# Computing the reciprocal standard deviation on GpSimd, with its semaphores, for all batches but the last

A Trainium2 kernel in raw Bass, reviewed for correctness before it was run.

## The reference

~~~python
import numpy as np
import jax
import jax.numpy as jnp
def _softmax(x, axis=-1):
    return jax.nn.softmax(x, axis=axis)
def _gelu(x):
    return jax.nn.gelu(x, approximate=True)
def _silu(x):
    return jax.nn.silu(x)
def _sigmoid(x):
    return jax.nn.sigmoid(x)
def _layernorm(x, axis=-1, eps=1e-05):
    m = jnp.mean(x, axis=axis, keepdims=True)
    v = jnp.var(x, axis=axis, keepdims=True)
    return (x - m) / jnp.sqrt(v + eps)
def _scatter_add(tgt, idx, src, axis=0):
    return tgt.at[idx].add(src)
def _segment_sum(src, seg, n):
    return jax.ops.segment_sum(src, seg, n)
kernel_name = 'mk_cond_seq_d1_seqx_r2_a484a7'
def setup_inputs(seed: int=0):
    np.random.seed(seed)
    _w = jnp.asarray
    def _rec_inputs():
        import jax
        import jax.numpy as jnp
        _rk = jax.random.key(seed)
        x = -7.109e-05 + 0.9999 * jax.random.normal(jax.random.fold_in(_rk, 1), (16, 512, 512), jnp.float32)
        _lenS = 512 - jax.random.randint(jax.random.fold_in(_rk, 7), (16,), 0, max(1, 512 // 4) + 1, jnp.int32)
        _lenS2 = 512 - jax.random.randint(jax.random.fold_in(_rk, 8), (16,), 0, max(1, 512 // 4) + 1, jnp.int32)
        itok_B_0_2 = jax.random.randint(jax.random.fold_in(_rk, 11), (16,), 0, 3, jnp.int32)
        return (x, itok_B_0_2)
    x, itok_B_0_2 = _rec_inputs()
    def _L0_cond_setup():
        import jax, jax.numpy as jnp
        import numpy as np
        H = 512
        EPS = 1e-05
        def _gelu(x):
            return jax.nn.gelu(x, approximate=False)
        key = jax.random.key(seed)
        ks = jax.random.split(key, 16)
        s = 1.0 / np.sqrt(H)
        inp = {'x': jax.random.normal(ks[0], (64, 512, H), dtype=jnp.float32), 'condition': jax.random.randint(ks[1], (64,), 0, 3), 'w1_nr': jax.random.normal(ks[2], (H, H), dtype=jnp.float32) * s, 'b1_nr': jnp.zeros((H,), dtype=jnp.float32), 'w2_nr': jax.random.normal(ks[3], (H, H), dtype=jnp.float32) * s, 'b2_nr': jnp.zeros((H,), dtype=jnp.float32), 'w1_tsr': jax.random.normal(ks[4], (H, H), dtype=jnp.float32) * s, 'b1_tsr': jnp.zeros((H,), dtype=jnp.float32), 'w2_tsr': jax.random.normal(ks[5], (H, H), dtype=jnp.float32) * s, 'b2_tsr': jnp.zeros((H,), dtype=jnp.float32), 'w1_sr': jax.random.normal(ks[6], (H, 2 * H), dtype=jnp.float32) * s, 'b1_sr': jnp.zeros((2 * H,), dtype=jnp.float32), 'w2_sr': jax.random.normal(ks[7], (2 * H, H), dtype=jnp.float32) * (1.0 / np.sqrt(2 * H)), 'b2_sr': jnp.zeros((H,), dtype=jnp.float32), 'w3_sr': jax.random.normal(ks[8], (H, H), dtype=jnp.float32) * s, 'b3_sr': jnp.zeros((H,), dtype=jnp.float32), 'gamma': jnp.ones((H,), dtype=jnp.float32), 'beta': jnp.zeros((H,), dtype=jnp.float32)}
        return inp
    _L0_cond_all = _L0_cond_setup()
    _L0_cond_in = {k: v for k, v in _L0_cond_all.items() if k in ('w1_nr', 'b1_nr', 'w2_nr', 'b2_nr', 'w1_tsr', 'b1_tsr', 'w2_tsr', 'b2_tsr', 'w1_sr', 'b1_sr', 'w2_sr', 'b2_sr', 'w3_sr', 'b3_sr', 'gamma', 'beta')}
    del _L0_cond_all
    return {'x': x, 'itok_B_0_2': itok_B_0_2, 'L0_cond_w1_nr': _L0_cond_in['w1_nr'], 'L0_cond_b1_nr': _L0_cond_in['b1_nr'], 'L0_cond_w2_nr': _L0_cond_in['w2_nr'], 'L0_cond_b2_nr': _L0_cond_in['b2_nr'], 'L0_cond_w1_tsr': _L0_cond_in['w1_tsr'], 'L0_cond_b1_tsr': _L0_cond_in['b1_tsr'], 'L0_cond_w2_tsr': _L0_cond_in['w2_tsr'], 'L0_cond_b2_tsr': _L0_cond_in['b2_tsr'], 'L0_cond_w1_sr': _L0_cond_in['w1_sr'], 'L0_cond_b1_sr': _L0_cond_in['b1_sr'], 'L0_cond_w2_sr': _L0_cond_in['w2_sr'], 'L0_cond_b2_sr': _L0_cond_in['b2_sr'], 'L0_cond_w3_sr': _L0_cond_in['w3_sr'], 'L0_cond_b3_sr': _L0_cond_in['b3_sr'], 'L0_cond_gamma': _L0_cond_in['gamma'], 'L0_cond_beta': _L0_cond_in['beta']}
def reference(x, itok_B_0_2, L0_cond_w1_nr, L0_cond_b1_nr, L0_cond_w2_nr, L0_cond_b2_nr, L0_cond_w1_tsr, L0_cond_b1_tsr, L0_cond_w2_tsr, L0_cond_b2_tsr, L0_cond_w1_sr, L0_cond_b1_sr, L0_cond_w2_sr, L0_cond_b2_sr, L0_cond_w3_sr, L0_cond_b3_sr, L0_cond_gamma, L0_cond_beta):
    import jax
    import jax.numpy as jnp
    def _L0_cond_ref(x, condition, w1_nr, b1_nr, w2_nr, b2_nr, w1_tsr, b1_tsr, w2_tsr, b2_tsr, w1_sr, b1_sr, w2_sr, b2_sr, w3_sr, b3_sr, gamma, beta):
        import jax, jax.numpy as jnp
        import numpy as np
        H = 512
        EPS = 1e-05
        def _gelu(x):
            return jax.nn.gelu(x, approximate=False)
        out_nr = _gelu(jnp.einsum('bth,hk->btk', x, w1_nr) + b1_nr)
        out_nr = jnp.einsum('bth,hk->btk', out_nr, w2_nr) + b2_nr
        out_tsr = _gelu(jnp.einsum('bth,hk->btk', x, w1_tsr) + b1_tsr)
        out_tsr = jnp.einsum('bth,hk->btk', out_tsr, w2_tsr) + b2_tsr
        h = _gelu(jnp.einsum('bth,hk->btk', x, w1_sr) + b1_sr)
        h = _gelu(jnp.einsum('bth,hk->btk', h, w2_sr) + b2_sr)
        out_sr = jnp.einsum('bth,hk->btk', h, w3_sr) + b3_sr
        c = condition[:, None, None]
        out = jnp.where(c == 0, out_nr, jnp.where(c == 1, out_tsr, jnp.where(c == 2, out_sr, jnp.zeros_like(x))))
        y = x + out
        mu = jnp.mean(y, axis=-1, keepdims=True)
        var = jnp.mean((y - mu) ** 2, axis=-1, keepdims=True)
        return (y - mu) * jax.lax.rsqrt(var + EPS) * gamma + beta
    x = _L0_cond_ref(x, itok_B_0_2, L0_cond_w1_nr, L0_cond_b1_nr, L0_cond_w2_nr, L0_cond_b2_nr, L0_cond_w1_tsr, L0_cond_b1_tsr, L0_cond_w2_tsr, L0_cond_b2_tsr, L0_cond_w1_sr, L0_cond_b1_sr, L0_cond_w2_sr, L0_cond_b2_sr, L0_cond_w3_sr, L0_cond_b3_sr, L0_cond_gamma, L0_cond_beta)
    return x
_drawn_inputs = setup_inputs
def setup_inputs(seed=0):
    import zlib
    import numpy as np
    out = dict(_drawn_inputs(seed))
    spreads = {'L0_cond_b1_nr': (0.0, 0.1),
     'L0_cond_b2_nr': (0.0, 0.1),
     'L0_cond_b1_tsr': (0.0, 0.332),
     'L0_cond_b2_tsr': (0.0, 0.1),
     'L0_cond_b1_sr': (0.0, 0.319),
     'L0_cond_b2_sr': (0.0, 0.1),
     'L0_cond_b3_sr': (0.0, 0.1),
     'L0_cond_gamma': (1.0, 0.2),
     'L0_cond_beta': (0.0, 0.1)}
    factors = {}
    for name, (base, spread) in spreads.items():
        noise = np.random.default_rng([zlib.crc32(name.encode()), seed]).standard_normal(out[name].shape)
        drawn = base * np.exp(spread * noise) if base else spread * noise
        out[name] = jnp.asarray(drawn.astype(out[name].dtype))
    for name, factor in factors.items():
        out[name] = (out[name] * factor).astype(out[name].dtype)
    return out
~~~

## The kernel before

This version passed the check below.

~~~python
from contextlib import ExitStack
import concourse.bass as bass
from concourse import mybir
P = 128
NBATCH = 16
T = 512
H = 512
HC = H // P
TT = T // P
EPS = 1e-5
NR, TSR, SR, NONE = 0, 1, 2, 3
W1, W2, W3 = {NR: 0, SR: 8, TSR: 28}, {NR: 4, SR: 16, TSR: 32}, {SR: 24}
N_WCHUNK = 36
PAIRS = {"nr": (0, 4), "sr1": (4, 4), "sr2": (8, 4), "sr3": (12, 2), "tsr": (14, 4)}
B1, B2 = {NR: 0, TSR: 4, SR: 8}, {SR: 16}
N_BCOL = 20
R_GAMMA, R_BETA, N_ROW = 3, 4, 5
POOL_FIRST = [("sr1", 0), ("sr1", 1)]
POOL_SR = [("sr2", 0), ("sr1", 2), ("sr1", 3), ("sr2", 1), ("sr2", 2), ("sr2", 3), ("sr3", 0), ("sr3", 1)]
POOL_TSR = [("tsr", n) for n in range(4)]
POOL_ALL = POOL_SR + POOL_TSR
ORDER = ([(0, 0), (0, 1), (1, 0), (1, 1), (2, 0), (3, 0), (2, 1), (3, 1)] +
         [(j, t) for t in (2, 3) for j in range(4)])
ORDER_SR = [(j, t) for j in range(2) for t in range(TT)] + [(j, t) for t in range(TT) for j in (2, 3)]
FINISHED_BY_OTHERS_END = 3
N_WARM, N_WARM_SHORT = 9, 14
def conditional_mlp(nc, x, x_t, cond, weights, bias_cols, rows, out):
    fp32, fp32r, i32 = mybir.dt.float32, mybir.dt.float32r, mybir.dt.int32
    ALU, ACT = mybir.AluOpType, mybir.ActivationFunctionType
    ctx = ExitStack()
    with ctx:
        def sb(name, shape, dt=fp32):
            return ctx.enter_context(nc.sbuf_tensor(name, shape, dt))
        def sem(name):
            return ctx.enter_context(nc.semaphore(name))
        w_place = (nc.sbuf_base + 31) // 32 * 32
        sb("w_slab", [P, N_WCHUNK, H])
        w_raw = nc.alloc_sbuf_tensor_at("w_raw", [P, N_WCHUNK, H], fp32, offset=w_place)
        w_lo = nc.alloc_sbuf_tensor_at("w_lo", [P, N_WCHUNK, H], fp32r, offset=w_place)
        w_hi = sb("w_hi", [P, N_WCHUNK, H], fp32r)
        stage = sb("stage", [P, 2, 2, T])
        x_hi = sb("x_hi", [P, HC, T], fp32r)
        x_lo = sb("x_lo", [P, HC, T], fp32r)
        g_hi = sb("g_hi", [P, 4, T], fp32r)
        g_lo = sb("g_lo", [P, 4, T], fp32r)
        y = sb("y", [P, TT, H])
        row = sb("row", [P, N_ROW, H])
        bcol = sb("bcol", [P, N_BCOL])
        cond_sb = sb("cond_sb", [1, NBATCH + 1], i32)
        bn = sb("bn", [P, TT, 6])
        mv = sb("mv", [P, TT, 2])
        var_eps = sb("var_eps", [P, TT])
        rstd = sb("rstd", [P, TT])
        power = sb("power", [P, TT])
        unused = sb("unused", [1, 1])
        bank = [ctx.enter_context(nc.psum_tensor(f"bank{i}", [P, 512], fp32)) for i in range(8)]
        g_hi32 = g_hi[:, :, :].bitcast(fp32)
        ones = nc.const_aps.tensor(1.0, [P, 512], mybir.dt.bfloat16)
        x_hi32 = x_hi[:, :, :].bitcast(fp32)
        w_hi32 = w_hi[:, :, :].bitcast(fp32)
        s_cond, s_pad = sem("s_cond"), sem("s_pad")
        s_const = sem("s_const")
        s_rows = sem("s_rows")
        s_power = sem("s_power")
        s_x_piece = [sem(f"s_x_piece{c}") for c in range(2)]
        s_w_piece = [sem(f"s_w_piece{c}") for c in range(2)]
        s_loaded = {(g, n): sem(f"s_loaded_{g}_{n}") for g, (_, count) in PAIRS.items()
                    for n in range(1 if g == "nr" else 0, count)}
        s_full = [sem(f"s_full{f}") for f in range(2)]
        s_stage = [sem(f"s_stage{f}") for f in range(2)]
        s_hi = sem("s_hi")
        s_first, s_first_w, s_nr = sem("s_first"), sem("s_first_w"), sem("s_nr")
        s_split = {g: sem(f"s_split_{g}") for g in ("sr1", "sr2", "sr3", "tsr")}
        s_x01, s_x23 = sem("s_x01"), sem("s_x23")
        s_h, s_g, s_gs = sem("s_h"), sem("s_g"), sem("s_gs")
        s_y, s_acc = sem("s_y"), sem("s_acc")
        s_row = [sem(f"s_x_row{t}") for t in range(TT)]
        s_xb, s_ev, s_bn, s_mv = sem("s_xb"), sem("s_ev"), sem("s_bn"), sem("s_mv")
        s_moments, s_var = sem("s_moments"), sem("s_var")
        s_own = sem("s_own")
        s_rstd, s_rstd_end = sem("s_rstd"), sem("s_rstd_end")
        s_v, s_v_end = sem("s_v"), sem("s_v_end")
        s_n = sem("s_n")
        s_fin, s_fin_end = sem("s_fin"), sem("s_fin_end")
        s_out = [sem(f"s_out{t}") for t in range(TT)]
        def take(eng, s, n=1):
            eng.wait_ge(s, n)
            eng.sem_inc(s, -n)
        def dispatch(eng, c, body):
            with eng.If_cmp(c, NR, "IS_EQ"):
                body(NR)
            with eng.Else():
                with eng.If_cmp(c, SR, "IS_EQ"):
                    body(SR)
                with eng.Else():
                    with eng.If_cmp(c, TSR, "IS_EQ"):
                        body(TSR)
                    with eng.Else():
                        body(NONE)
        def first_condition(eng):
            eng.wait_ge(s_cond, 16)
            eng.wait_ge(s_pad, 1)
            c = eng.alloc_register(f"condition_{eng.engine.name}")
            eng.reg_load(c, cond_sb[0:1, 0:1])
            return c
        def batch(eng, c, b, step):
            def read_next():
                nxt = cond_sb[0:1, b + 1:b + 2] if isinstance(b, int) else cond_sb[0:1, bass.ds(b + 1, 1)]
                eng.reg_load(c, nxt)
            dispatch(eng, c, lambda kind: step(kind, read_next))
        def n_hidden(kind):
            return {NR: 4, TSR: 4, SR: 8, NONE: 0}[kind]
        def hidden_bank(kind, j):
            if kind != SR:
                return j
            return (3, 2)[j] if j < 2 else 4 + (j - 2) % 4
        def pair(item):
            group, n = item
            first = 2 * (PAIRS[group][0] + n)
            return slice(first, first + 2)
        block = ctx.enter_context(nc.Block())
        @block.sync
        def _(eng):
            x_rows = x.rearrange("b (p c) h -> b p c h", c=TT)
            out_rows = out.rearrange("b (p c) h -> b p c h", c=TT)
            x_halves = x_t.rearrange("b f p n -> (b f) p n")
            def load_pair(item):
                group, n = item
                eng.dma_start(w_raw[:, pair(item), :], weights[PAIRS[group][0] + n].rearrange("p (c n) -> p c n", c=2)
                              ).then_inc(s_loaded[item], 16)
            def tile_of(dram, b, t):
                return dram[bass.ds(b, 1), :, t, :].rearrange("a p h -> p (a h)")
            def store(b, t, finished=s_fin):
                take(eng, finished)
                eng.dma_start(tile_of(out_rows, b, t), y[:, t, :]).then_inc(s_out[t], 16)
            def load_row(b, t):
                eng.dma_start(y[:, t, :], tile_of(x_rows, b, t)).then_inc(s_row[t], 16)
            def load_x(half, f):
                eng.dma_start(stage[:, f, :, :], half.rearrange("p (c n) -> p c n", c=2)).then_inc(s_full[f], 16)
            for c in range(2):
                n = slice(c * T, c * T + T)
                eng.dma_start(stage[:, 0, c, :], x_halves[0][:, n]).then_inc(s_x_piece[c], 16)
                eng.dma_start(w_raw[:, c, :], weights[0][:, n]).then_inc(s_w_piece[c], 16)
            load_x(x_halves[1], 1)
            load_pair(("nr", 1))
            eng.dma_start(bcol[:, :], bias_cols).then_inc(s_const, 16)
            for item in [("nr", 2), ("nr", 3)] + POOL_FIRST:
                load_pair(item)
            eng.dma_start(row[:, :, :].rearrange("p r h -> p (r h)"), rows.rearrange("r h -> (r h)").partition_broadcast(P)
                          ).then_inc(s_rows, 16)
            for f in range(2):
                take(eng, s_stage[f])
                load_x(x_halves[2 + f], f)
            for t in range(TT):
                load_row(0, t)
            landed = POOL_FIRST + POOL_ALL
            for item in POOL_ALL:
                eng.wait_ge(s_loaded[landed[landed.index(item) - 2]], 16)
                load_pair(item)
            def step(b, last=False):
                if not last:
                    for f in range(2):
                        take(eng, s_stage[f])
                        load_x(x_halves[bass.ds(b * 2 + (2 + f), 1), :, :].rearrange("a p n -> p (a n)"), f)
                def reload(t):
                    take(eng, s_out[t], 16)
                    load_row(b, t)
                for t in range(TT):
                    store(b - 1, t)
                    if t >= 2:
                        reload(t - 2)
                reload(2)
                reload(3)
            with eng.Fori(1, NBATCH - 1) as b:
                step(b)
            step(NBATCH - 1, True)
            for t in range(TT):
                store(NBATCH - 1, t, s_fin if t < FINISHED_BY_OTHERS_END else s_fin_end)
            for t in range(TT):
                take(eng, s_out[t], 16)
        @block.tensor
        def _(eng):
            def product(dst, a_hi, a_lo, b_hi, b_lo, first, final):
                eng.matmul(dst, a_hi, b_hi, start=first, stop=False)
                eng.matmul(dst, a_hi, b_lo, start=False, stop=False)
                return eng.matmul(dst, a_lo, b_hi, start=False, stop=final)
            def layer1(kind, j):
                dst, n = bank[hidden_bank(kind, j)][:, :], bass.ts(j % HC, P)
                for c in range(HC):
                    w = W1[kind] + HC * (j // HC) + c
                    sums = product(dst, w_hi[:, w, n], w_lo[:, w, n], x_hi[:, c, :], x_lo[:, c, :], c == 0, c == HC - 1)
                sums.then_inc(s_h, 1)
            def layer2_sr(j, i):
                w, n = W2[SR] + j, bass.ts(i, P)
                return product(bank[i][:, :], w_hi[:, w, n], w_lo[:, w, n], g_hi[:, j % 4, :], g_lo[:, j % 4, :], j == 0, j == 7)
            def last_layer(w, order, claim):
                seen = 0
                for j, t in order:
                    if j == seen:
                        take(eng, s_gs)
                        seen += 1
                    if claim and j == 0:
                        take(eng, s_acc)
                    n = bass.ts(t, P)
                    sums = product(bank[4 + t][:, :], g_hi[:, j, n], g_lo[:, j, n], w_hi[:, w + j, :], w_lo[:, w + j, :],
                                   j == 0, j == HC - 1)
                    if j == HC - 1:
                        sums.then_inc(s_y, 1)
            def x_taken(f):
                eng.sem_inc(s_stage[f], 1)
            def part(j, c, which):
                dst, n, w = bank[j][:, :], bass.ts(j, P), W1[NR] + c
                a, b = (w_lo if which == 2 else w_hi), (x_lo if which == 1 else x_hi)
                return eng.matmul(dst, a[:, w, n], b[:, c, :], start=c == 0 and which == 0, stop=c == HC - 1 and which == 2)
            def step(kind, read_next):
                if kind == NR:
                    take(eng, s_x01, 1)
                    for c in range(2):
                        eng.wait_ge(s_first, c + 1)
                        eng.wait_ge(s_first_w, c + 1)
                        for which in range(3):
                            if which == 1:
                                if c == 0:
                                    eng.wait_ge(s_nr, 1)
                                else:
                                    take(eng, s_x01, 1)
                                    x_taken(0)
                            if which == 2:
                                eng.wait_ge(s_nr, 2 + c)
                            for j in range(HC):
                                part(j, c, which)
                        if c == 0:
                            read_next()
                    take(eng, s_x23, 1)
                    for c in (2, 3):
                        if c == 3:
                            take(eng, s_x23, 1)
                            x_taken(1)
                        eng.wait_ge(s_first, 3 + c)
                        if c == 2:
                            eng.wait_ge(s_nr, 4)
                        for j in range(2):
                            part(j, c, 0)
                            part(j, c, 1)
                        eng.wait_ge(s_nr, 3 + c)
                        for j in range(2):
                            sums = part(j, c, 2)
                            if c == 3:
                                sums.then_inc(s_h, 1)
                    for j in (2, 3):
                        for c in (2, 3):
                            for which in range(3):
                                sums = part(j, c, which)
                        sums.then_inc(s_h, 1)
                    eng.wait_ge(s_nr, 8)
                    last_layer(W2[kind], ORDER, claim=True)
                    return
                take(eng, s_x01, 2)
                x_taken(0)
                take(eng, s_x23, 2)
                x_taken(1)
                if kind == NONE:
                    read_next()
                    return
                if kind == TSR:
                    eng.wait_ge(s_split["tsr"], 4)
                    for j in range(HC):
                        layer1(kind, j)
                        if j == 0:
                            read_next()
                    last_layer(W2[kind], ORDER, claim=True)
                    return
                eng.wait_ge(s_split["sr1"], 2)
                for j in range(4):
                    if j >= 2:
                        take(eng, s_acc)
                    layer1(kind, j)
                    if j == 0:
                        read_next()
                for first in (0, 2, 4):
                    eng.wait_ge(s_split["sr2"], first // 2 + 1)
                    for j in (first, first + 1):
                        if j != 1:
                            take(eng, s_gs)
                        for i in range(HC):
                            if j == 0 and i == 2:
                                take(eng, s_gs)
                            layer2_sr(j, i)
                    if first < 4:
                        for j in (first + 4, first + 5):
                            if j < 6:
                                take(eng, s_acc)
                            eng.wait_ge(s_split["sr1"], 4)
                            layer1(kind, j)
                eng.wait_ge(s_split["sr2"], 4)
                take(eng, s_gs, 2)
                for i in range(HC):
                    layer2_sr(6, i)
                    layer2_sr(7, i).then_inc(s_h, 1)
                eng.wait_ge(s_split["sr3"], 2)
                last_layer(W3[SR], ORDER_SR, claim=False)
            for _ in range(N_WARM):
                eng.matmul(bank[7][:, :], ones[:, 0:P], ones, start=True, stop=True)
            for _ in range(N_WARM_SHORT):
                eng.matmul(bank[7][:, 0:P], ones[:, 0:P], ones[:, 0:P], start=True, stop=True)
            eng.sem_inc(s_acc, 4)
            eng.sem_inc(s_x01, 1)
            eng.sem_inc(s_x23, 1)
            cond_of = first_condition(eng)
            def kinds(b):
                def read_next():
                    eng.reg_load(cond_of, cond_sb[0:1, bass.ds(b + 1, 1)])
                def body(kind):
                    with nc.body(f"tensor_kind_{kind}", valid_engines=[eng.engine]):
                        ahead = eng.mark_branch_hint_location()
                        step(kind, read_next)
                        eng.br("tensor_kinds_end").branch_hint(ahead)
                def test(kind, otherwise):
                    eng.br_cmp(cond_of, kind, on_true=f"tensor_kind_{kind}", on_false=otherwise, comp_op="IS_EQ")
                test(NR, "tensor_not_nr")
                body(NR)
                with nc.body("tensor_not_nr", valid_engines=[eng.engine]):
                    test(SR, "tensor_not_sr")
                body(SR)
                with nc.body("tensor_not_sr", valid_engines=[eng.engine]):
                    test(TSR, f"tensor_kind_{NONE}")
                body(TSR)
                body(NONE)
                nc.switch_bb("tensor_kinds_end")
            with eng.Fori(0, NBATCH) as b:
                kinds(b)
        @block.scalar
        def _(eng):
            def gelu(psum, slot, col, landed=1):
                if landed:
                    take(eng, s_h, landed)
                b = bcol[:, col:col + 1]
                eng.activation(g_hi[:, slot, :], psum, ACT.Gelu, bias=b)
                eng.activation(psum, psum, ACT.Gelu, bias=b).then_inc(s_g, 1)
            def split_x(f):
                take(eng, s_full[f], 16)
                eng.copy(x_hi[:, 2 * f:2 * f + 2, :], stage[:, f, :, :]).then_inc(s_hi, 1)
            def body(kind, read_next, last):
                read_next()
                for j in range(n_hidden(kind)):
                    gelu(bank[hidden_bank(kind, j)][:, :], j % 4, B1[kind] + j)
                if kind == SR:
                    for i in range(HC):
                        gelu(bank[i][:, :], i, B2[SR] + i, (1, 1, 2, 0)[i])
                if not last:
                    split_x(0)
                    split_x(1)
                for t in range(FINISHED_BY_OTHERS_END if last else TT):
                    take(eng, s_v)
                    if kind != NONE:
                        eng.sem_inc(s_acc, 1)
                    take(eng, s_rstd)
                    eng.activation(y[:, t, :], y[:, t, :], ACT.Copy, scale=rstd[:, t:t + 1]).then_inc(s_n, 1)
            eng.dma_start(cond_sb[:, 0:NBATCH], cond.rearrange("(a b) -> a b", a=1)).then_inc(s_cond, 16)
            eng.wait_ge(s_power, 1)
            eng.activation(unused[0:1, :], power[0:1, 0:1], ACT.Gelu)
            def hi(dst, src, landed):
                eng.wait_ge(landed, 16)
                eng.copy(dst, src).then_inc(s_first, 1)
            for c in range(2):
                hi(x_hi[:, c, :], stage[:, 0, c, :], s_x_piece[c])
            for c in (2, 3):
                hi(x_hi[:, c, :], stage[:, 1, c - 2, :], s_full[1])
            eng.sem_inc(s_full[1], -16)
            for c in (2, 3):
                hi(w_hi[:, c, :], w_raw[:, c, :], s_loaded["nr", 1])
            for n in (2, 3):
                hi(w_hi[:, pair(("nr", n)), :], w_raw[:, pair(("nr", n)), :], s_loaded["nr", n])
            eng.wait_ge(s_const, 16)
            cond_of = first_condition(eng)
            with eng.Fori(0, NBATCH - 1) as b:
                batch(eng, cond_of, b, lambda kind, read_next: body(kind, read_next, False))
            batch(eng, cond_of, NBATCH - 1, lambda kind, read_next: body(kind, read_next, True))
        @block.vector
        def _(eng):
            def lo_chunk(psum, slot):
                take(eng, s_g)
                eng.tensor_tensor(g_lo[:, slot, :], psum, g_hi32[:, slot, :], ALU.subtract).then_inc(s_gs, 1)
            def split_x(f, done, n):
                c = slice(2 * f, 2 * f + 2)
                take(eng, s_hi)
                eng.tensor_tensor(x_lo[:, c, :], stage[:, f, :, :], x_hi32[:, c, :], ALU.subtract).then_inc(done, n)
            def made_in(kind, t):
                return y[:, t, :] if kind == NONE else bank[4 + t][:, :]
            def residual(kind, t):
                take(eng, s_xb)
                if kind != NONE:
                    take(eng, s_y)
                    eng.tensor_tensor(bank[4 + t][:, :], bank[4 + t][:, :], y[:, t, :], ALU.add).then_inc(s_ev, 1)
            def stats(kind, t):
                if kind != NONE:
                    take(eng, s_ev)
                eng.bn_stats(bn[:, t, :], made_in(kind, t)).then_inc(s_bn, 1)
            def moments(kind, t):
                take(eng, s_bn)
                eng.bn_aggr(mv[:, t, :], bn[:, t, :]).then_inc(s_mv, 1)
            def centre(kind, t, done=s_v):
                eng.scalar_tensor_tensor(out=y[:, t, :], in0=made_in(kind, t), scalar=mv[:, t, 0:1], in1=row[:, R_GAMMA, :],
                                         op0=ALU.subtract, op1=ALU.mult).then_inc(done, 1)
            def variance(t):
                take(eng, s_mv)
                eng.tensor_scalar(var_eps[:, t:t + 1], mv[:, t:t + 1, 1], EPS, None, ALU.add).then_inc(s_var, 1)
            def finish(kind, t):
                take(eng, s_v_end)
                take(eng, s_rstd_end)
                eng.scalar_tensor_tensor(out=y[:, t, :], in0=y[:, t, :], scalar=rstd[:, t:t + 1], in1=row[:, R_BETA, :],
                                         op0=ALU.mult, op1=ALU.add).then_inc(s_fin_end, 1)
            def hidden(kind):
                for j in range(n_hidden(kind)):
                    lo_chunk(bank[hidden_bank(kind, j)][:, :], j % 4)
                if kind == SR:
                    for i in range(HC):
                        lo_chunk(bank[i][:, :], i)
            def body(kind, read_next):
                read_next()
                hidden(kind)
                split_x(0, s_x01, 2)
                split_x(1, s_x23, 2)
                eng.wait_ge(s_rows, 16)
                for t in range(0, TT, 2):
                    residual(kind, t)
                    residual(kind, t + 1)
                    stats(kind, t)
                    stats(kind, t + 1)
                    moments(kind, t)
                    moments(kind, t + 1)
                    take(eng, s_mv, 2)
                    eng.sem_inc(s_moments, 2)
                    centre(kind, t)
                    centre(kind, t + 1)
            def body_end(kind, read_next):
                hidden(kind)
                residual(kind, 0)
                stats(kind, 0)
                residual(kind, 1)
                moments(kind, 0)
                stats(kind, 1)
                variance(0)
                centre(kind, 0)
                moments(kind, 1)
                residual(kind, 2)
                variance(1)
                centre(kind, 1)
                stats(kind, 2)
                moments(kind, 2)
                variance(2)
                centre(kind, 2)
                residual(kind, 3)
                stats(kind, 3)
                moments(kind, 3)
                variance(3)
                centre(kind, 3, s_v_end)
                finish(kind, 3)
            eng.memset(cond_sb[0:1, NBATCH:NBATCH + 1], 0).then_inc(s_pad, 1)
            def lo(dst, raw, hi32, n_first, done):
                if n_first:
                    eng.wait_ge(s_first, n_first)
                eng.tensor_tensor(dst, raw, hi32, ALU.subtract).then_inc(done, 1)
            def x_low(c, n_first, done):
                lo(x_lo[:, c, :], stage[:, c // 2, c % 2, :], x_hi32[:, c, :], n_first, done)
            def w_low(c, n_first):
                lo(w_lo[:, c, :], w_raw[:, c, :], w_hi32[:, c, :], n_first, s_nr)
            for c in range(2):
                eng.wait_ge(s_w_piece[c], 16)
                eng.tensor_copy(w_hi[:, c, :], w_raw[:, c, :]).then_inc(s_first_w, 1)
                x_low(c, c + 1, (s_nr, s_x01)[c])
                eng.wait_ge(s_first_w, c + 1)
                w_low(c, 0)
            x_low(2, 3, s_nr)
            x_low(3, 4, s_x23)
            w_low(2, 5)
            w_low(3, 6)
            for n in (2, 3):
                w_low(pair(("nr", n)), 5 + n)
            cond_of = first_condition(eng)
            with eng.Fori(0, NBATCH - 1) as b:
                batch(eng, cond_of, b, body)
            batch(eng, cond_of, NBATCH - 1, body_end)
        @block.gpsimd
        def _(eng):
            def split_hi(item):
                c = pair(item)
                eng.wait_ge(s_loaded[item], 16)
                eng.tensor_scalar(w_hi[:, c, :], w_raw[:, c, :], 1.0, 0.0, ALU.mult, ALU.add).then_inc(s_own, 1)
            def split_lo(item):
                c = pair(item)
                take(eng, s_own)
                eng.tensor_tensor(w_lo[:, c, :], w_raw[:, c, :], w_hi32[:, c, :], ALU.subtract).then_inc(s_split[item[0]], 1)
            def split(item):
                split_hi(item)
                split_lo(item)
            def add_bias(kind):
                for t in range(TT):
                    take(eng, s_row[t], 16)
                    if kind == NONE:
                        eng.sem_inc(s_xb, 1)
                    else:
                        eng.tensor_tensor(y[:, t, :], y[:, t, :], row[:, kind, :], ALU.add).then_inc(s_xb, 1)
            def deviations(t, n):
                take(eng, s_moments, n)
                eng.tensor_scalar(var_eps[:, t:t + n], mv[:, t:t + n, 1], EPS, None, ALU.add).then_inc(s_var, n)
                take(eng, s_var, n)
                eng.tensor_tensor(rstd[:, t:t + n], var_eps[:, t:t + n], power[:, t:t + n], ALU.pow).then_inc(s_rstd, n)
            def deviation_end(t, done=s_rstd):
                take(eng, s_var)
                eng.tensor_tensor(rstd[:, t:t + 1], var_eps[:, t:t + 1], power[:, t:t + 1], ALU.pow).then_inc(done, 1)
            def shift(t):
                take(eng, s_n)
                eng.tensor_tensor(y[:, t, :], y[:, t, :], row[:, R_BETA, :], ALU.add).then_inc(s_fin, 1)
            def deviations_of_all():
                for t in (0, 2):
                    deviations(t, 2)
            def shift_all():
                for t in range(TT):
                    shift(t)
            def bias(kind, read_next):
                read_next()
                add_bias(kind)
            def bias_end(kind, read_next):
                add_bias(kind)
            eng.memset(power[:, :], -0.5).then_inc(s_power, 1)
            eng.wait_ge(s_power, 1)
            for item in POOL_FIRST:
                split(item)
            eng.wait_ge(s_rows, 16)
            cond_of = first_condition(eng)
            cond_of_0 = eng.alloc_register("first_condition_Pool")
            eng.reg_load(cond_of_0, cond_sb[0:1, 0:1])
            def first(kind, read_next):
                read_next()
                add_bias(kind)
                if kind == NR:
                    deviations(0, 2)
                    split_hi(POOL_SR[0])
                    deviations(2, 2)
                    split_lo(POOL_SR[0])
                    for item in POOL_SR[1:6]:
                        split(item)
                    shift_all()
                    for item in POOL_SR[6:]:
                        split(item)
                elif kind == SR:
                    for item in POOL_SR:
                        split(item)
                    deviations_of_all()
                    shift_all()
                elif kind == TSR:
                    for item in POOL_TSR:
                        split(item)
                    deviations_of_all()
                    shift_all()
                    for item in POOL_SR:
                        split(item)
                else:
                    deviations_of_all()
                    shift_all()
                    for item in POOL_SR:
                        split(item)
            batch(eng, cond_of, 0, first)
            batch(eng, cond_of, 1, bias)
            with eng.If_cmp(cond_of_0, TSR, "IS_NE"):
                for item in POOL_TSR:
                    split(item)
            with eng.Fori(2, NBATCH - 1) as b:
                deviations_of_all()
                shift_all()
                batch(eng, cond_of, b, bias)
            deviations_of_all()
            shift_all()
            batch(eng, cond_of, NBATCH - 1, bias_end)
            deviation_end(0)
            deviation_end(1)
            shift(0)
            deviation_end(2)
            shift(1)
            shift(2)
            deviation_end(3, s_rstd_end)
def kernel(x, itok_B_0_2, L0_cond_w1_nr, L0_cond_b1_nr, L0_cond_w2_nr, L0_cond_b2_nr, L0_cond_w1_tsr, L0_cond_b1_tsr,
           L0_cond_w2_tsr, L0_cond_b2_tsr, L0_cond_w1_sr, L0_cond_b1_sr, L0_cond_w2_sr, L0_cond_b2_sr, L0_cond_w3_sr,
           L0_cond_b3_sr, L0_cond_gamma, L0_cond_beta):
    import numpy as np
    import concourse.bacc as bacc
    from concourse.bass_utils import run_bass_kernel_spmd
    x = np.ascontiguousarray(x)
    def by_column(w):
        h, n = w.shape
        return np.asarray(w).reshape(P, HC, n // H, H).transpose(1, 2, 0, 3).reshape(-1, P, H)
    def by_half(w):
        h, n = w.shape
        return np.asarray(w).reshape(P, HC, n // H, H).transpose(2, 1, 0, 3).reshape(-1, P, H)
    def by_chunk(w):
        return np.asarray(w).reshape(-1, P, H)
    chunks = np.concatenate([
        by_column(L0_cond_w1_nr), by_chunk(L0_cond_w2_nr), by_half(L0_cond_w1_sr), by_chunk(L0_cond_w2_sr),
        by_chunk(L0_cond_w3_sr), by_column(L0_cond_w1_tsr), by_chunk(L0_cond_w2_tsr)])
    arrays = {
        "x": x,
        "x_t": np.ascontiguousarray(
            x.reshape(NBATCH, P, TT, P, HC).transpose(0, 4, 3, 2, 1).reshape(NBATCH, 2, 2, P, T).transpose(0, 1, 3, 2, 4)
        ).reshape(NBATCH, 2, P, 2 * T),
        "cond": np.ascontiguousarray(itok_B_0_2),
        "weights": np.ascontiguousarray(chunks.reshape(N_WCHUNK // 2, 2, P, H).transpose(0, 2, 1, 3)).reshape(-1, P, 2 * H),
        "bias_cols": np.ascontiguousarray(np.concatenate([
            np.asarray(L0_cond_b1_nr), np.asarray(L0_cond_b1_tsr), np.asarray(L0_cond_b1_sr), np.asarray(L0_cond_b2_sr)]).reshape(N_BCOL, P).T),
        "rows": np.stack([np.asarray(a) for a in (L0_cond_b2_nr, L0_cond_b2_tsr, L0_cond_b3_sr, L0_cond_gamma, L0_cond_beta)]),
    }
    nc = bacc.Bacc("TRN2", target_bir_lowering=False, num_devices=1)
    args = [nc.dram_tensor(n, a.shape, mybir.dt.from_np(a.dtype), kind="ExternalInput").ap() for n, a in arrays.items()]
    out = nc.dram_tensor("out", x.shape, mybir.dt.float32, kind="ExternalOutput").ap()
    conditional_mlp(nc, *args, out)
    result = run_bass_kernel_spmd(nc, [arrays], core_ids=[0])
    return result.results[0]["out"]
~~~

## The change

For every batch except the last, GpSimd turns the variances of two row tiles into `rstd` as `(var + EPS) ** -0.5`. The change does the add and the power in one `scalar_tensor_tensor`. This drops the intermediate write to `var_eps` and the wait on `s_var` between the two old instructions, which shortens the path from `s_moments` to `s_rstd`. The last batch keeps its `variance` and `deviation_end` pair.

~~~diff
--- before.py
+++ after.py
@@ -502,11 +502,9 @@
                     else:
                         eng.tensor_tensor(y[:, t, :], y[:, t, :], row[:, kind, :], ALU.add).then_inc(s_xb, 1)
             def deviations(t, n):
                 take(eng, s_moments, n)
-                eng.tensor_scalar(var_eps[:, t:t + n], mv[:, t:t + n, 1], EPS, None, ALU.add).then_inc(s_var, n)
-                take(eng, s_var, n)
-                eng.tensor_tensor(rstd[:, t:t + n], var_eps[:, t:t + n], power[:, t:t + n], ALU.pow).then_inc(s_rstd, n)
+                eng.scalar_tensor_tensor(rstd[:, t:t + n], mv[:, t:t + n, 1], EPS, power[:, t:t + n], ALU.add, ALU.pow).then_inc(s_rstd, n)
             def deviation_end(t, done=s_rstd):
                 take(eng, s_var)
                 eng.tensor_tensor(rstd[:, t:t + 1], var_eps[:, t:t + 1], power[:, t:t + 1], ALU.pow).then_inc(done, 1)
             def shift(t):
~~~

## The check

The check is the build for the chip, then a run in the instruction-level simulator with its race detector on. The run must end, and the outputs must be finite and agree with the reference within bounds. The ways it can end:

A. it passes
B. a data race: two accesses to the same memory (SBUF, PSUM or DRAM) that nothing orders, a PSUM bank conflict among them
C. a semaphore race: a wait that different increments can meet, or an increment or clear that is not ordered with a wait and can change what the wait sees
D. deadlock or hang: instructions wait on each other for ever, whether the build finds the cycle, the simulator stops, or the run times out
E. NaN or inf turns up in an output or on the way
F. wrong values: finite, but they differ from the reference by more than the check allows
G. a read of memory that was never written or still holds another tile's data, or an access out of bounds
H. the build refuses the kernel: no space, an operand or instruction that the hardware rules do not allow, or a check of the builder such as low-precision accumulation
I. the chip stops the program with an error

## The review, before the run

Only `deviations(t, n)` on the gpsimd queue changes. It is called for (0, 2) and (2, 2) in each of batches 0 to 14.

**Instruction and engine (most doubtful).** The new line is `eng.scalar_tensor_tensor(rstd[:, t:t + n], mv[:, t:t + n, 1], EPS, power[:, t:t + n], ALU.add, ALU.pow)` on GpSimd.
- In the passing version GpSimd computes only with `memset`, `tensor_scalar` and `tensor_tensor`.
- `scalar_tensor_tensor` appears only in `centre` and `finish`, both on vector.
- The old code shows that `pow` is accepted on GpSimd inside a `tensor_tensor`. That does not show that the three-operand form has a Pool encoding.
- The Trainium skill's "GPSIMD Engine Reference" describes dispatch as a lookup of a routine by opcode. A Vector opcode therefore does not come to Pool for free, and the page's examples include `tensor_tensor` but not this form.
- The work split points the same way. Scaling by `rstd` is done on scalar and `shift` adds beta on GpSimd. The fused scale and shift exists only as `finish` on vector.
- A Python method on the engine object would not settle the matter, because the build for the chip checks the instruction against its engine.

**Operands.** The positional order out, in0, scalar, in1, op0, op1 matches the keyword order in `centre`. All tensors are fp32 in SBUF on 128 partitions. `mv[:, t:t + n, 1]` is [128, 2] with a step of 2 elements, the same pattern the old `tensor_scalar` read. Output and `power` are [128, 2]. Nothing touches PSUM. Safe.

**Order of operations.** `(mv + EPS) pow power`, with `power` memset to -0.5, is the old arithmetic. `op0=ADD`, `op1=POW` is right. No new NaN source appears.

**`power` initialised.** `eng.memset(power[:, :], -0.5).then_inc(s_power, 1)` is followed by `eng.wait_ge(s_power, 1)` on the same queue. Safe.

**`s_var`.** The old code added 2 and took 2 per call, a net of zero. Both are gone. In the last batch `variance` adds 1 four times and `deviation_end` takes 1 four times. Balanced.

**`s_moments`.** Vector adds 2 per pair after `take(eng, s_mv, 2)`, and GpSimd takes 2 per call. That is 4 against 4 per batch.

**`s_rstd`.** Two calls add 2 each, and scalar takes 1 for each of four tiles. The two increments come from one engine in order, as with `s_xb` in `add_bias`. No wait can be met by a stranger's increment.

**Removed same-engine wait.** `take(eng, s_var, n)` ordered the `var_eps` write before its read. `var_eps` is no longer an intermediate here, so nothing needs the wait.

**`mv` reused in the next batch.** The old wait also proved that the `mv` read had finished. A chain now does this:
- the fused op increments `s_rstd`, scalar takes it and increments `s_n`;
- `shift` takes `s_n` and increments `s_fin`, then SP stores, takes `s_out[t]` and reloads the row, which increments `s_row[t]`;
- `add_bias` increments `s_xb`, `residual` takes it, and `bn_aggr` follows later on vector.

Every link is a semaphore, and it holds for kind NONE through `eng.sem_inc(s_xb, 1)`. Safe.

**`rstd` overwritten.** Scalar's read of tile t ends before `s_n`. All four `s_n` are taken in `shift_all` before the next batch's `deviations`, or before `deviation_end(0)`. Safe.

**`var_eps` in the last batch.** Only vector's `variance` writes it now, and it writes each column before `deviation_end` reads it. No stale read.

**First batch, NR.** `split_hi(POOL_SR[0])` sits between the two calls and uses only `s_loaded[item]`, `s_own` and weights. `split_lo` still takes `s_own`. No deadlock.

The synchronisation closes everywhere. What remains is whether the build accepts `scalar_tensor_tensor` on Pool, and nothing in the code supports that it does.

A 0.35, B 0.02, C 0.01, D 0.01, E 0.01, F 0.02, G 0.01, H 0.56, I 0.01.

Forecast: H.

## The result

The version was refused by the build.

~~~text
ValueError: I-1991: Engine Pool is invalid for TensorScalarPtr instruction. Must be DVE. A scalar_tensor_tensor runs only on the Vector engine (DVE), and the compiler refuses the program. Use nc.vector.scalar_tensor_tensor
  line 91, in dispatch: body(NR)
  line 110, in <lambda>: dispatch(eng, c, lambda kind: step(kind, read_next))
  line 536, in first: deviations(0, 2)
  line 506, in deviations: eng.scalar_tensor_tensor(rstd[:, t:t + n], mv[:, t:t + n, 1], EPS, power[:, t:t + n], ALU.add, ALU.pow).then_inc(s_rstd, n)
~~~

## The repair

A later version passed the same check. Against the failing version:

~~~diff
--- before.py
+++ after.py
@@ -22,8 +22,8 @@
 ORDER = ([(0, 0), (0, 1), (1, 0), (1, 1), (2, 0), (3, 0), (2, 1), (3, 1)] +
          [(j, t) for t in (2, 3) for j in range(4)])
 ORDER_SR = [(j, t) for j in range(2) for t in range(TT)] + [(j, t) for t in range(TT) for j in (2, 3)]
-FINISHED_BY_OTHERS_END = 3
-N_WARM, N_WARM_SHORT = 9, 14
+FINISHED_BY_OTHERS_END = TT - 1
+N_WARM, N_WARM_SHORT = 9, 3
 def conditional_mlp(nc, x, x_t, cond, weights, bias_cols, rows, out):
     fp32, fp32r, i32 = mybir.dt.float32, mybir.dt.float32r, mybir.dt.int32
     ALU, ACT = mybir.AluOpType, mybir.ActivationFunctionType
@@ -76,12 +76,12 @@
         s_y, s_acc = sem("s_y"), sem("s_acc")
         s_row = [sem(f"s_x_row{t}") for t in range(TT)]
         s_xb, s_ev, s_bn, s_mv = sem("s_xb"), sem("s_ev"), sem("s_bn"), sem("s_mv")
-        s_moments, s_var = sem("s_moments"), sem("s_var")
+        s_moments, s_eps, s_var = sem("s_moments"), sem("s_eps"), sem("s_var")
         s_own = sem("s_own")
         s_rstd, s_rstd_end = sem("s_rstd"), sem("s_rstd_end")
         s_v, s_v_end = sem("s_v"), sem("s_v_end")
         s_n = sem("s_n")
-        s_fin, s_fin_end = sem("s_fin"), sem("s_fin_end")
+        s_fin, s_fin_end = sem("s_fin"), [sem(f"s_fin_end{h}") for h in range(2)]
         s_out = [sem(f"s_out{t}") for t in range(TT)]
         def take(eng, s, n=1):
             eng.wait_ge(s, n)
@@ -118,6 +118,9 @@
             group, n = item
             first = 2 * (PAIRS[group][0] + n)
             return slice(first, first + 2)
+        halves = [slice(0, H // 2), slice(H // 2, H)]
+        out_end = [out.rearrange("b (p c) h -> b p c h", c=TT)[NBATCH - 1, :, TT - 1, h] for h in halves]
+        y_end = [y[:, TT - 1, h] for h in halves]
         block = ctx.enter_context(nc.Block())
         @block.sync
         def _(eng):
@@ -130,8 +133,8 @@
                               ).then_inc(s_loaded[item], 16)
             def tile_of(dram, b, t):
                 return dram[bass.ds(b, 1), :, t, :].rearrange("a p h -> p (a h)")
-            def store(b, t, finished=s_fin):
-                take(eng, finished)
+            def store(b, t):
+                take(eng, s_fin)
                 eng.dma_start(tile_of(out_rows, b, t), y[:, t, :]).then_inc(s_out[t], 16)
             def load_row(b, t):
                 eng.dma_start(y[:, t, :], tile_of(x_rows, b, t)).then_inc(s_row[t], 16)
@@ -174,10 +177,12 @@
             with eng.Fori(1, NBATCH - 1) as b:
                 step(b)
             step(NBATCH - 1, True)
+            for t in range(TT - 1):
+                store(NBATCH - 1, t)
+            take(eng, s_fin_end[0])
+            eng.dma_start(out_end[0], y_end[0]).then_inc(s_out[TT - 1], 16)
             for t in range(TT):
-                store(NBATCH - 1, t, s_fin if t < FINISHED_BY_OTHERS_END else s_fin_end)
-            for t in range(TT):
-                take(eng, s_out[t], 16)
+                take(eng, s_out[t], 32 if t == TT - 1 else 16)
         @block.tensor
         def _(eng):
             def product(dst, a_hi, a_lo, b_hi, b_lo, first, final):
@@ -188,6 +193,8 @@
                 dst, n = bank[hidden_bank(kind, j)][:, :], bass.ts(j % HC, P)
                 for c in range(HC):
                     w = W1[kind] + HC * (j // HC) + c
+                    if kind == SR and j == 0 and c % 2 == 0:
+                        eng.wait_ge(s_split["sr1"], 1 + c // 2)
                     sums = product(dst, w_hi[:, w, n], w_lo[:, w, n], x_hi[:, c, :], x_lo[:, c, :], c == 0, c == HC - 1)
                 sums.then_inc(s_h, 1)
             def layer2_sr(j, i):
@@ -270,7 +277,6 @@
                             read_next()
                     last_layer(W2[kind], ORDER, claim=True)
                     return
-                eng.wait_ge(s_split["sr1"], 2)
                 for j in range(4):
                     if j >= 2:
                         take(eng, s_acc)
@@ -341,9 +347,9 @@
                 take(eng, s_full[f], 16)
                 eng.copy(x_hi[:, 2 * f:2 * f + 2, :], stage[:, f, :, :]).then_inc(s_hi, 1)
             def body(kind, read_next, last):
-                read_next()
                 for j in range(n_hidden(kind)):
                     gelu(bank[hidden_bank(kind, j)][:, :], j % 4, B1[kind] + j)
+                read_next()
                 if kind == SR:
                     for i in range(HC):
                         gelu(bank[i][:, :], i, B2[SR] + i, (1, 1, 2, 0)[i])
@@ -376,6 +382,8 @@
             with eng.Fori(0, NBATCH - 1) as b:
                 batch(eng, cond_of, b, lambda kind, read_next: body(kind, read_next, False))
             batch(eng, cond_of, NBATCH - 1, lambda kind, read_next: body(kind, read_next, True))
+            take(eng, s_fin_end[1])
+            eng.dma_start(out_end[1], y_end[1]).then_inc(s_out[TT - 1], 16)
         @block.vector
         def _(eng):
             def lo_chunk(psum, slot):
@@ -402,14 +410,15 @@
             def centre(kind, t, done=s_v):
                 eng.scalar_tensor_tensor(out=y[:, t, :], in0=made_in(kind, t), scalar=mv[:, t, 0:1], in1=row[:, R_GAMMA, :],
                                          op0=ALU.subtract, op1=ALU.mult).then_inc(done, 1)
-            def variance(t):
-                take(eng, s_mv)
-                eng.tensor_scalar(var_eps[:, t:t + 1], mv[:, t:t + 1, 1], EPS, None, ALU.add).then_inc(s_var, 1)
-            def finish(kind, t):
+            def variance(t, n=1):
+                take(eng, s_mv, n)
+                eng.tensor_scalar(var_eps[:, t:t + n], mv[:, t:t + n, 1], EPS, None, ALU.add).then_inc(s_var, n)
+            def finish(t):
                 take(eng, s_v_end)
                 take(eng, s_rstd_end)
-                eng.scalar_tensor_tensor(out=y[:, t, :], in0=y[:, t, :], scalar=rstd[:, t:t + 1], in1=row[:, R_BETA, :],
-                                         op0=ALU.mult, op1=ALU.add).then_inc(s_fin_end, 1)
+                for h in range(2):
+                    eng.scalar_tensor_tensor(out=y_end[h], in0=y_end[h], scalar=rstd[:, t:t + 1], in1=row[:, R_BETA, halves[h]],
+                                             op0=ALU.mult, op1=ALU.add).then_inc(s_fin_end[h], 1)
             def hidden(kind):
                 for j in range(n_hidden(kind)):
                     lo_chunk(bank[hidden_bank(kind, j)][:, :], j % 4)
@@ -429,8 +438,11 @@
                     stats(kind, t + 1)
                     moments(kind, t)
                     moments(kind, t + 1)
-                    take(eng, s_mv, 2)
-                    eng.sem_inc(s_moments, 2)
+                    if t == 0:
+                        take(eng, s_mv, 2)
+                        eng.sem_inc(s_moments, 2)
+                    else:
+                        variance(t, 2)
                     centre(kind, t)
                     centre(kind, t + 1)
             def body_end(kind, read_next):
@@ -455,7 +467,7 @@
                 moments(kind, 3)
                 variance(3)
                 centre(kind, 3, s_v_end)
-                finish(kind, 3)
+                finish(TT - 1)
             eng.memset(cond_sb[0:1, NBATCH:NBATCH + 1], 0).then_inc(s_pad, 1)
             def lo(dst, raw, hi32, n_first, done):
                 if n_first:
@@ -494,16 +506,28 @@
             def split(item):
                 split_hi(item)
                 split_lo(item)
-            def add_bias(kind):
-                for t in range(TT):
+            def split_lo_chunk(item, c):
+                if c == 0:
+                    take(eng, s_own)
+                n = pair(item).start + c
+                lo = eng.tensor_tensor(w_lo[:, n, :], w_raw[:, n, :], w_hi32[:, n, :], ALU.subtract)
+                if c == 1:
+                    lo.then_inc(s_split[item[0]], 1)
+            def add_bias(kind, tiles=range(TT)):
+                for t in tiles:
                     take(eng, s_row[t], 16)
                     if kind == NONE:
                         eng.sem_inc(s_xb, 1)
                     else:
                         eng.tensor_tensor(y[:, t, :], y[:, t, :], row[:, kind, :], ALU.add).then_inc(s_xb, 1)
             def deviations(t, n):
-                take(eng, s_moments, n)
-                eng.scalar_tensor_tensor(rstd[:, t:t + n], mv[:, t:t + n, 1], EPS, power[:, t:t + n], ALU.add, ALU.pow).then_inc(s_rstd, n)
+                if t == 0:
+                    take(eng, s_moments, n)
+                    eng.tensor_scalar(var_eps[:, t:t + n], mv[:, t:t + n, 1], EPS, None, ALU.add).then_inc(s_eps, n)
+                    take(eng, s_eps, n)
+                else:
+                    take(eng, s_var, n)
+                eng.tensor_tensor(rstd[:, t:t + n], var_eps[:, t:t + n], power[:, t:t + n], ALU.pow).then_inc(s_rstd, n)
             def deviation_end(t, done=s_rstd):
                 take(eng, s_var)
                 eng.tensor_tensor(rstd[:, t:t + 1], var_eps[:, t:t + 1], power[:, t:t + 1], ALU.pow).then_inc(done, 1)
@@ -523,15 +547,22 @@
                 add_bias(kind)
             eng.memset(power[:, :], -0.5).then_inc(s_power, 1)
             eng.wait_ge(s_power, 1)
-            for item in POOL_FIRST:
-                split(item)
+            split(POOL_FIRST[0])
+            split_hi(POOL_FIRST[1])
+            split_lo_chunk(POOL_FIRST[1], 0)
             eng.wait_ge(s_rows, 16)
             cond_of = first_condition(eng)
             cond_of_0 = eng.alloc_register("first_condition_Pool")
             eng.reg_load(cond_of_0, cond_sb[0:1, 0:1])
             def first(kind, read_next):
                 read_next()
-                add_bias(kind)
+                if kind == SR:
+                    split_lo_chunk(POOL_FIRST[1], 1)
+                    add_bias(kind)
+                else:
+                    add_bias(kind, (0, 1))
+                    split_lo_chunk(POOL_FIRST[1], 1)
+                    add_bias(kind, (2, 3))
                 if kind == NR:
                     deviations(0, 2)
                     split_hi(POOL_SR[0])
@@ -560,11 +591,21 @@
                     for item in POOL_SR:
                         split(item)
             batch(eng, cond_of, 0, first)
-            batch(eng, cond_of, 1, bias)
-            with eng.If_cmp(cond_of_0, TSR, "IS_NE"):
-                for item in POOL_TSR:
-                    split(item)
-            with eng.Fori(2, NBATCH - 1) as b:
+            def split_tsr(items):
+                with eng.If_cmp(cond_of_0, TSR, "IS_NE"):
+                    for item in items:
+                        split(item)
+            def second(kind, read_next):
+                bias(kind, read_next)
+                ahead = len(POOL_TSR) if kind == TSR else 3
+                split_tsr(POOL_TSR[:ahead])
+                deviations_of_all()
+                shift_all()
+                if ahead < len(POOL_TSR):
+                    split_tsr(POOL_TSR[ahead:])
+            batch(eng, cond_of, 1, second)
+            batch(eng, cond_of, 2, bias)
+            with eng.Fori(3, NBATCH - 1) as b:
                 deviations_of_all()
                 shift_all()
                 batch(eng, cond_of, b, bias)
~~~

## Which parts matter

Each of these was run through the same check:

- only the part of the repair at lines 191 to 347 (from `sums = product(dst, w_hi[:, w, n], w_lo[:, w, n], x_hi[:, c, :], x_lo[`) of the failing version: was refused by the build, as before
- the repair without its part at lines 191 to 347 (from `sums = product(dst, w_hi[:, w, n], w_lo[:, w, n], x_hi[:, c, :], x_lo[`) of the failing version: passed the check
- the repair without its part at lines 526 to 567 (from `for item in POOL_FIRST:`) of the failing version: passed the check

## Why

**The fault.** One line causes the refusal. In `deviations`, on the gpsimd queue:

`eng.scalar_tensor_tensor(rstd[:, t:t + n], mv[:, t:t + n, 1], EPS, power[:, t:t + n], ALU.add, ALU.pow).then_inc(s_rstd, n)`

Here `eng` is GpSimd, which the tool calls Pool. The builder turns a `scalar_tensor_tensor` into the instruction it names TensorScalarPtr and accepts it on one engine only: "Engine Pool is invalid for TensorScalarPtr instruction. Must be DVE." In this call the scalar is the constant `EPS`, not a [P, 1] operand. The call was refused all the same.

**How the message arises.** The refusal comes while the Python code is being traced, before any simulation.
- `batch(eng, cond_of, 0, first)` calls `dispatch`, which traces every kind whatever the data hold, and starts with `body(NR)`.
- Inside `first`, `read_next()` and `add_bias(kind)` are traced without objection.
- The NR branch then calls `deviations(0, 2)`. This is the first call to `deviations` in code order, and its new line raises the error.

No semaphore count, value or buffer lifetime takes part. Each of the other calls to `deviations` holds the same instruction.

**Neighbouring code that is allowed.** `centre` and `finish` call `scalar_tensor_tensor` on the vector queue, and they stood in the version that passed. That version also ran `tensor_scalar` with immediates and `tensor_tensor` with `ALU.pow` on GpSimd. So neither `pow` on GpSimd nor the fused form is refused in itself. The pairing of the fused form with that engine is.

**What the repair does.** Its `deviations` has no `scalar_tensor_tensor`.
- For `t == 0`, GpSimd again does `tensor_scalar` into `var_eps`, then `tensor_tensor` with `ALU.pow`.
- For the other pair, vector adds `EPS` through `variance(t, 2)`, and GpSimd does only the power.

This is a cure: the illegal instruction is gone, and the same result is computed by permitted ones.

The new `s_eps` and the `if t == 0` in vector's `body` belong to this division of work. Vector now increments `s_var` in every batch, so the handover from GpSimd to itself gets a semaphore of its own. By the code, that keeps a wait from being met by the other engine's increments. Sharing `s_var` for both was not run.

**What is unrelated.**
- The part at lines 191 to 347 (the moved `s_split["sr1"]` waits and scalar's later `read_next()`) leaves the refusal in place when applied alone, and the repair passes without it.
- The repair also passes without the part at lines 526 to 567 (the reordered weight splits and `second`).
- The halved last store, the `s_fin_end` list and the warm-up counts do not touch `deviations`. They were not run apart from the rest.

**Smallest repair.** Restoring the three removed lines of `deviations` gives back the version before the change, which passed. Moving the fused instruction to vector, as the tool suggests, was not run. It would move the increments of `s_rstd` in these batches to vector and need the `pow` op there, which nothing printed uses.

**Not settled.** The program was never simulated. The runs do not show whether the fused line would give the right values, or whether the handover without `s_var` is free of races.

## On a chip

The compiler refuses the program, so nothing reaches a chip and no wrong result can come from it there. This rests on the tool message; nothing shown says what GpSimd would do with such an instruction if it were issued.

## The review in hindsight

The forecast was right, and so was the cause. The deciding step was to list what the passing version runs on each engine: "`scalar_tensor_tensor` appears only in `centre` and `finish`, both on vector." It was followed by the remark that `pow` inside a `tensor_tensor` "does not show that the three-operand form has a Pool encoding." The review also saw that a method on the engine object proves nothing, because the build checks the instruction against its engine.

The argument from the work split (`finish` on vector against `shift` on GpSimd) was only circumstantial: it shows how the code was arranged, not what the engine allows. The review did not rest on it alone. The closed semaphore chains for `s_moments`, `s_rstd` and `mv` were neither confirmed nor refuted, since the build stopped first.

## What to carry to other kernels

When a change fuses two instructions into one, check that the fused form is legal on the engine that issues it. Seeing each operation accepted there in a simpler form does not prove it: here `pow` inside `tensor_tensor` was accepted on GpSimd, yet `scalar_tensor_tensor` was refused. List the instruction kinds that a passing version already runs on that queue, and treat any new kind as the first suspect. `scalar_tensor_tensor` runs only on the Vector engine, even when its scalar is a constant.
